# A change to a kernel

A Trainium2 kernel in raw Bass. Each change is traced through the code before it is run; then its result is given, and at the end why.

## The inputs

From the reference program:

~~~python
kernel_name = 'mk_xattn_ffn_d4_seqx_r8_7e9906'
~~~

The reference program's inputs, by name, type and shape:

~~~text
x: float32 [8, 128, 256]
ctx_2048: float32 [8, 128, 256]
L0_xattn_ln_w: float32 [256]
L0_xattn_ln_b: float32 [256]
L0_xattn_wq: float32 [2048, 256]
L0_xattn_wq_scale: float32 []
L0_xattn_q_in_scale: float32 [256]
L0_xattn_wqx: float32 [2048, 256]
L0_xattn_wqx_scale: float32 []
L0_xattn_qx_in_scale: float32 [256]
L0_xattn_wk: float32 [1024, 256]
L0_xattn_wk_scale: float32 []
L0_xattn_k_in_scale: float32 [256]
L0_xattn_wv: float32 [1024, 256]
L0_xattn_wv_scale: float32 []
L0_xattn_v_in_scale: float32 [256]
L0_xattn_w_kv_x: float32 [2048, 256]
L0_xattn_qln_w: float32 [128]
L0_xattn_qln_b: float32 [128]
L0_xattn_kln_w: float32 [128]
L0_xattn_kln_b: float32 [128]
L0_xattn_qxln_w: float32 [128]
L0_xattn_qxln_b: float32 [128]
L0_xattn_kxln_w: float32 [128]
L0_xattn_kxln_b: float32 [128]
L0_xattn_wproj: float32 [256, 4096]
L0_xattn_proj_w_scale: float32 []
L0_xattn_proj_in_scale: float32 []
L0_xattn_proj_smooth: float32 [4096]
L0_ffn_gate_weight: float32 [32, 256]
L0_ffn_gate_up_proj: float32 [32, 192, 256]
L0_ffn_down_proj: float32 [32, 256, 96]
L0_ffn_layer_alpha: float32 []
L1_xattn_q_w: float32 [256, 2048]
L1_xattn_q_b: float32 [2048]
L1_xattn_k_w: float32 [256, 2048]
L1_xattn_k_b: float32 [2048]
L1_xattn_v_w: float32 [256, 2048]
L1_xattn_v_b: float32 [2048]
L1_xattn_ki_w: float32 [256, 2048]
L1_xattn_ki_b: float32 [2048]
L1_xattn_vi_w: float32 [256, 2048]
L1_xattn_vi_b: float32 [2048]
L1_xattn_o_w: float32 [2048, 256]
L1_xattn_o_b: float32 [256]
L1_xattn_nq_s: float32 [2048]
L1_xattn_nkt_s: float32 [2048]
L1_xattn_nki_s: float32 [2048]
L1_ffn_Wr: float32 [256, 8]
L1_ffn_br: float32 [8]
L1_ffn_Wd: float32 [8, 256, 16]
L1_ffn_bd: float32 [8, 16]
L1_ffn_Wu: float32 [8, 16, 256]
L1_ffn_bu: float32 [8, 256]
L2_xattn_Wh: float32 [2, 128, 128]
L2_xattn_wg_w: float32 [256, 256]
L2_xattn_wo_w: float32 [256, 256]
L2_xattn_gn_gamma: float32 [256]
L2_xattn_gn_beta: float32 [256]
L2_ffn_w1: float32 [1024, 256]
L2_ffn_w2: float32 [256, 1024]
L3_xattn_Wq: float32 [256, 2048]
L3_xattn_Wk: float32 [256, 512]
L3_xattn_Wv: float32 [256, 512]
L3_xattn_Wo: float32 [2048, 256]
L3_xattn_q_norm_w: float32 [128]
L3_xattn_k_norm_w: float32 [128]
L3_ffn_gate_w: float32 [8, 256]
L3_ffn_w1: float32 [8, 256, 176]
L3_ffn_w2: float32 [8, 176, 256]
L3_ffn_w3: float32 [8, 256, 176]
L3_ffn_sw1: float32 [256, 176]
L3_ffn_sw2: float32 [176, 256]
L3_ffn_sw3: float32 [256, 176]
~~~

## The kernel

This version passes the check below. Parts that the changes do not touch are left out, as marked.

~~~python
from contextlib import ExitStack, contextmanager
import concourse.bass as bass
import numpy as np
from concourse import mybir
from concourse.alu_op_type import AluOpType as ALU
F32 = mybir.dt.float32
F32R = mybir.dt.float32r
BF16 = mybir.dt.bfloat16
U16 = mybir.dt.uint16
ACT = mybir.ActivationFunctionType
X = mybir.AxisListType.X
P = 128
TILES = 8
D = 256
KC = D // P
BANK = 512
HU = BANK // P
# ... lines 18 to 22 left out
EARLY, FIRST_UP = 2, 3
# ... lines 24 to 32 left out
    def sem(self, name):
        return self.nc.alloc_semaphore(name=name)
# ... lines 35 to 62 left out
    at, start = {}, 0
    for name, n in list(VECTORS.items()) + [(s, 1) for s in SCALARS]:
        at[name] = (start, n)
# ... lines 66 to 101 left out
def token_moments(v, res, src, tiles):
    v.drain()
    for i, t in enumerate(tiles):
        v.bn_stats(res.stats[:, i, :], tile_of(src, t))
    v.drain()
    for i, t in enumerate(tiles):
        v.bn_aggr(res.moments[:, t, :], res.stats[:, i, :])
    v.drain()
def march(vts, steps, work):
    last = max(s for _, due in work for s in due)
    for g in range(vts * steps + last):
        for function, due in work:
            for k, s in enumerate(due):
                b, left = divmod(g - s, steps)
# ... lines 116 to 118 left out
    def __init__(self, mem, name, per_tile, before=0):
        self.sem = mem.sem(name)
        self.per_tile, self.before = per_tile, before
    def at(self, b, count):
        return b * self.per_tile + count - self.before
    def wait(self, eng, value):
        if value > 0:
            eng.wait_ge(self.sem, value)
def layer0_attention(nc, top, res, w, before):
    PASSES, VTS = 2, 2 * TILES
    UNITS = [("k", 0), ("q", 0), ("k", 1), ("q", 1), ("v", 0), ("q", 2), ("v", 1), ("q", 3)]
    STEPS = len(UNITS)
    NORMED = [i for i, unit in enumerate(UNITS) if unit[0] != "v"]
    PLAIN = [i for i, unit in enumerate(UNITS) if unit[0] == "v"]
    QUERY = [i for i, unit in enumerate(UNITS) if unit[0] == "q"]
# ... lines 134 to 137 left out
    with phase_memory(nc, "l0a") as mem:
# ... lines 139 to 279 left out
        def _(pe):
# ... lines 281 to 289 left out
            def project(b, i):
# ... lines 291 to 293 left out
                if G >= 3:
                    pb, pi = divmod(G - 3, STEPS)
# ... lines 296 to 310 left out
                else:
# ... lines 312 to 314 left out
                    for c in range(KC):
                        for n, part in enumerate(parts):
# ... lines 317 to 350 left out
            def project_out(b, a):
# ... lines 352 to 355 left out
                for h in range(HU):
                    for n, part in enumerate(wp):
# ... lines 358 to 371 left out
            def first_up(k):
# ... lines 373 to 379 left out
                n, up = divmod(k, 2)
# ... lines 381 to 390 left out
        def _(v):
# ... lines 392 to 401 left out
            for i, (scale, weight) in enumerate((("qx", "wqx"), ("q", "wq"), ("k", "wk"), ("v", "wv"))):
# ... lines 403 to 405 left out
            for p, name in enumerate(("qxln", "qln")):
                for i, part in enumerate("wb"):
# ... lines 408 to 445 left out
            def low(n):
                kind, u, core = chunk_kind(n)
                v.wait_ge(w_high, n + 1)
                cols = slice(u * BANK, (u + 1) * BANK)
# ... lines 450 to 468 left out
            def quantise(b, i):
                b += 1
                core, t = divmod(b, TILES)
# ... lines 472 to 475 left out
                part = slice(i * D, (i + 1) * D)
# ... lines 477 to 498 left out
            def round_mixed(b, a):
                mixed.wait(v, mixed.at(b, a + 1))
                mixed_taken.wait(v, mixed_taken.at(b, a))
                first = a * HU if b >= TILES else 16 + a * HU
                v.tensor_tensor(y16[:].rearrange("p (h n) -> p h n", h=HU), heads(mix_bank),
                                along(inv_smooth[:, first:first + HU], P), ALU.mult).then_inc(mixed_read.sem, 1)
                split(y16[:], m16[:], BANK, lambda: cat_done.wait(v, cat_done.at(b, a))).then_inc(cat_split.sem, 1)
            def add_to_x(b, _):
                projected_out.wait(v, projected_out.at(b, NA))
                xt = res.x[:, b % TILES, :]
                v.scalar_tensor_tensor(xt, out_bank[:, 0:D], out_scale[:, 0:1], xt, ALU.mult, ALU.add)\
# ... lines 510 to 545 left out
        def _(act):
# ... lines 547 to 557 left out
            def high(n):
                kind, u, core = chunk_kind(n)
                cols = slice(u * BANK, (u + 1) * BANK)
# ... lines 561 to 572 left out
            def out_high(p, a):
# ... lines 574 to 576 left out
                rows_of = slice(a * HU, (a + 1) * HU)
                act.activation(wp[0][:, rows_of, :], raw_p[:, rows_of, :], ACT.Copy).then_inc(p_high, 1)
# ... lines 579 to 647 left out
        def _(g):
# ... lines 649 to 658 left out
            def quantise(b, i):
# ... lines 660 to 665 left out
                part = slice(i * D, (i + 1) * D)
# ... lines 667 to 678 left out
            def out_low(p, a):
                g.wait_ge(p_high, p * NA + a + 1)
                rows_of = slice(a * HU, (a + 1) * HU)
                g.tensor_tensor(wp[1][:, rows_of, :], raw_p[:, rows_of, :], wp[0][:, rows_of, :].bitcast(F32),
# ... lines 683 to 695 left out
class Gate:
    def __init__(self, mem, res, name, n, weights, norm, bank):
        self.res, self.n, self.weights, self.norm, self.bank = res, n, weights, norm, bank
# ... lines 699 to 718 left out
    def softmax(self, v, bias=None):
        v.wait_ge(self.logits_made, 1)
        logits = self.view()
        if bias is not None:
# ... lines 723 to 733 left out
    def share(self, v, values, out, floor=None):
        v.tensor_reduce(self.row[0][:], values, X, ALU.add)
        v.drain()
        if floor is not None:
# ... lines 738 to 755 left out
    def top_two(self, v):
        first, second, rest, scratch = (w[:] for w in self.work)
        self.first_largest(v, self.probs[:], first, scratch)
        v.scalar_tensor_tensor(rest, first, -2.0, self.probs[:], ALU.mult, ALU.add)
        v.drain()
        self.first_largest(v, rest, second, scratch)
        v.tensor_tensor(first, first, second, ALU.add)
        v.drain()
        v.tensor_tensor(scratch, first, self.probs[:], ALU.mult)
        v.drain()
        return scratch
def layer0_experts(nc, top, res, w, bias, before):
    E, NCH, INTER = 32, 24, 96
    HALVES, HALF = 2, 4 * P
    NF = HALVES * NCH
    LAG = 10
    DEEP = LAG + 1
# ... lines 773 to 780 left out
    NEXT_ROWS, NEXT = [NCH + LAG + 3, NCH + LAG + 4], [NCH + LAG + 5, NCH + LAG + 6]
# ... lines 782 to 787 left out
    with phase_memory(nc, "l0f") as mem:
# ... lines 789 to 794 left out
        product = mem.sb("product", [DEEP, HALF])
        hidden = mem.sb("hidden", [2, HALF])
# ... lines 797 to 821 left out
        hidden_done = Steady(mem, "l0f_hidden_done", 1)
# ... lines 823 to 829 left out
        gate_banks, up_banks, late_bank, down_banks = res.banks[0:2], res.banks[2:4], res.banks[5], res.banks[6:8]
        w_gate, w_up, w_down, w_route = (res.place["l0_" + k] for k in ("e_gate", "e_up", "e_down", "route"))
        block = mem.ctx.enter_context(nc.Block())
        @block.sync
        def _(sp):
            wide = E * 96 // PIECES
            for i in range(PIECES):
                cols = slice(i * wide, (i + 1) * wide)
# ... lines 838 to 840 left out
        def _(pe):
# ... lines 842 to 878 left out
            def up_products(n, _):
                h, j = divmod(n, NCH)
# ... lines 881 to 885 left out
                for bank, weights in ((gate_banks[n % 2], w_gate), (up_banks[n % 2], w_up)):
                    if weights is w_up and n < FIRST_UP:
                        weights = res.first_up
                    elif weights is w_up and h == 0 and (j == FIRST_UP or j % (NCH // PIECES) == 0):
                        pe.wait_ge(up_loaded[j // (NCH // PIECES)], 16)
# ... lines 891 to 894 left out
            def down_products(n, _):
                h, j = divmod(n, NCH)
                hidden_done.wait(pe, hidden_done.at(n, 1))
# ... lines 898 to 901 left out
                for t in range(4):
                    mm = pe.matmul(down_banks[t // 2][:, (t % 2) * D:(t % 2 + 1) * D], hidden[:, n % 2, t * P:(t + 1) * P],
                                   w_down[:, j, :], start=(j == 0 and t % 2 == 0), stop=(j == NCH - 1),
                                   skip_group_check=True)
                mm.then_inc(down_made.sem, 1)
            march(NF, 1, [(once(LOGITS, gate_logits), [0]), (up_products, [0]), (once(TURN_WEIGHTS, turn_weights), [0]),
                          (once(PAIRS, turn_later), [0]), (down_products, [LAG + 1]),
                          (once(NEXT, turn_next), [0])])
            product_done.wait(pe, product_done.at(NF - 1, 1))
# ... lines 911 to 915 left out
        def _(act):
# ... lines 917 to 940 left out
            def spread_weights(n, _):
                h, j = divmod(n, NCH)
                if j == 0:
                    act.wait_ge(weights_out, 16 * (h + 1))
                hidden_done.wait(act, hidden_done.at(n - RING, 1))
                row = j * P
                while row < (j + 1) * P:
                    e = row // INTER
                    rows_of = min((e + 1) * INTER, (j + 1) * P) - row
                    act.dma_start(spread[row - j * P:row - j * P + rows_of, n % RING, :],
                                  res.l0_weights[e:e + 1, h * HALF:(h + 1) * HALF].broadcast_to([rows_of, HALF]))\
                       .then_inc(spread_in[n % RING], 16)
                    row += rows_of
# ... lines 954 to 959 left out
            march(NF, 1, [(silu_of, [0]), (once(KEPT, keep_logits), [0]), (once(SHIFT, exponentials), [0]),
# ... lines 961 to 963 left out
        def _(v):
            def token_rows(tiles):
                for t in tiles:
# ... lines 967 to 971 left out
            def normalise(values, out, floor=None):
                v.tensor_reduce(row[0][:], values, X, ALU.add)
                v.drain()
                if floor is not None:
# ... lines 976 to 1046 left out
            def multiply(n, _):
                silu_done.wait(v, silu_done.at(n, 1))
                hidden_done.wait(v, hidden_done.at(n - DEEP, 1))
                v.tensor_tensor(product[:, n % DEEP, :], silu[:, n % 2, :], up_banks[n % 2][:], ALU.mult)\
                 .then_inc(product_done.sem, 1)
            def weigh(n, _):
                v.wait_ge(spread_in[n % RING], 32 * (n // RING + 1))
                down_made.wait(v, down_made.at(n - 2, 1))
                v.tensor_tensor(hidden[:, n % 2, :], product[:, n % DEEP, :], spread[:, n % RING, :], ALU.mult)\
                 .then_inc(hidden_done.sem, 1)
            def add_to_x(h):
                down_made.wait(v, down_made.at((h + 1) * NCH - 1, 1))
                for k in range(2):
                    xt = res.x[:, 4 * h + 2 * k:4 * h + 2 * k + 2, :].rearrange("p a n -> p (a n)")
                    v.tensor_tensor(xt, xt, down_banks[k][:], ALU.add).then_inc(x_done, 1)
# ... lines 1062 to 1072 left out
            march(NF, 1, [(weigh, [LAG]), (multiply, [0]), (once(SHIFT, shift_logits), [0]),
# ... lines 1074 to 1076 left out
                          (once(SPLIT, finish_weights), [0]), (once([NCH - 1, NF - 1], add_to_x), [LAG + 1]),
# ... lines 1078 to 1102 left out
def layer1_attention(nc, top, res, w, bias, before):
    EPS, PAIR = 1e-6, 2 * P
    PAIRS, GROUPS, NU, NA, HALF = TILES // 2, 4, 8, 8, 4 * P
    PERIODS = PAIRS + 1
    STEPS = 24
# ... lines 1108 to 1117 left out
    ring_units = sorted([(s, 1, ("k", u)) for u, s in enumerate(KEYS)] + [(s, 1, ("q", u)) for u, s in enumerate(QUERIES)]
                        + [(s, 1, ("v", u)) for u, s in enumerate(VALUES)]
# ... lines 1120 to 1125 left out
    last_units = [unit for _, unit in sorted([(s, ("k3", t)) for t, s in enumerate(L3_KEYS)]
                                             + [(s, ("v3", t)) for t, s in enumerate(L3_VALUES)]
                                             + [(s, ("t3", t)) for t, s in enumerate(L3_TURNED)]
                                             + [(s, ("k2", n)) for n, s in enumerate(L2_KEYS)])]
    with phase_memory(nc, "l1a") as mem:
# ... lines 1131 to 1257 left out
        def _(pe):
            def project(kind, p, u):
# ... lines 1260 to 1269 left out
                elif kind == "v":
                    g, tt = divmod(u, 2)
# ... lines 1272 to 1341 left out
            def project_l2_keys(p, n):
                if p < PAIRS:
                    return
                h, half = divmod(n, 2)
# ... lines 1346 to 1350 left out
            def score(period, j):
                p, (g, tt) = period - 1, divmod(j, 2)
# ... lines 1353 to 1372 left out
            def mix(period, j):
                p, (g, tt) = period - 1, divmod(j, 2)
# ... lines 1375 to 1383 left out
            def project_out(period, j):
                p, (g, tt) = period - 1, divmod(j, 2)
# ... lines 1386 to 1392 left out
                for h in range(HU):
                    mm = pe.matmul(out_bank[:, tt * D:(tt + 1) * D], mixed_t[:, j % 2, h * P:(h + 1) * P],
                                   weights["o"][:, g * HU + h, :], start=(j == 0 and h == 0),
                                   stop=(g == GROUPS - 1 and h == HU - 1), skip_group_check=True)
# ... lines 1397 to 1404 left out
        def _(v):
# ... lines 1406 to 1433 left out
            def keep_values(p, u):
                if p == PAIRS:
                    return
                g, tt = divmod(u, 2)
# ... lines 1438 to 1512 left out
            def add_to_x(period, _):
# ... lines 1514 to 1517 left out
                xt = res.x[:, 2 * p:2 * p + 2, :]
                v.tensor_tensor(xt, xt, bias.rows["o"].unsqueeze(1).broadcast_to([P, 2, D]), ALU.add)
                v.drain()
                v.tensor_tensor(xt, xt, out_bank[:].rearrange("p (a n) -> p a n", a=2), ALU.add).then_inc(x_done.sem, 1)
# ... lines 1522 to 1543 left out
        def _(act):
# ... lines 1545 to 1603 left out
            def keep_l2_keys(p, n):
                if p == PAIRS:
                    h, half = divmod(n, 2)
# ... lines 1607 to 1637 left out
            def query_rstd(p, _):
                if p < PAIRS:
                    q_var_ready.wait(g, q_var_ready.at(p, 1))
                    g.tensor_tensor(q_rstd[:], q_var[:], res.minus_half[:, 0:2], ALU.pow).then_inc(q_rstd_ready.sem, 1)
            def l3_key_rstd(p, t):
                if p == PAIRS:
                    l3_var_ready.wait(g, t + 1)
                    l3_rows_normed.wait(g, t - 1)
                    g.tensor_tensor(l3_rstd[:, t % 2, :], l3_var[:, t % 2, :], res.minus_half[:, 0:HU], ALU.pow)\
                     .then_inc(l3_rstd_ready.sem, 1)
            def scale_probs(period, j):
                p = period - 1
                if p < 0:
                    return
                inv_ready.wait(g, inv_ready.at(p, j + 1))
                pr = heads(probs[:, j % 2, :])
                g.tensor_tensor(pr, pr, along(row_inv[:, j, :], P), ALU.mult).then_inc(probs_ready.sem, 1)
            def f_token_rstd(period, _):
                if period == PAIRS:
                    g.wait_ge(f_var_ready, 1)
                    g.tensor_tensor(res.f_rstd[:, 0:F_TILES], res.f_var[:, 0:F_TILES], res.minus_half[:, 0:F_TILES], ALU.pow)\
                     .then_inc(f_rstd_ready, 1)
            march(PERIODS, STEPS, [(scale_probs, later(SCORE, 2)), (f_token_rstd, [STEPS - 8]), (key_rstd, later(KEY_SUM, 1)),
                                   (query_rstd, later(QUERY_SUM, 1)), (add_keys, KEYS), (add_queries, QUERIES),
                                   (l3_key_rstd, L3_KEYS)])
def layer3(nc, top, res, w, out):
    EPS = 1e-6
    NA, STEPS = 4, 8
    UNIT = [0, 2, 4, 6]
    NORM = [5]
    E, WIDTH, HALVES, HALF = 8, 176, 2, 4 * P
    TOTAL, RING = (E + 1) * WIDTH, 4
    CHUNKS = [(c, min(P, TOTAL - c)) for c in range(0, TOTAL, P)]
    NCH = len(CHUNKS)
    NF = HALVES * NCH
    SIDE = P // 2
    FIRST_UP = TILES * STEPS - 1
    DOWN, DEEP = 7, 8
    VTS = (FIRST_UP + NF + DOWN) // STEPS + 1
    F_VAR = [(t + 2) * STEPS + 1 for t in range(TILES - 2)] + [65, 69]
    F_ROWS = [(t + 2) * STEPS + 3 for t in range(TILES - 2)] + [66, 70]
    F_TURN = [(t + 2) * STEPS + 4 for t in range(TILES - 2)] + [67, 71]
# ... lines 1680 to 1686 stand in the diff
        keys, values = res.l3_keys, res.l3_values
        rows = mem.sb("rows", [2, D])
        xn_t, q_rows, squares = res.l3_xn_t, res.l3_q_rows, res.l3_squares
        q_t = mem.sb("q_t", [2, BANK])
        probs = mem.sb("probs", [2, BANK])
        probs_t = mem.sb("probs_t", [2, BANK])
        mixed_t = mem.sb("mixed_t", [2, BANK])
        stats = mem.sb("stats", [6])
        moments = mem.sb("moments", [2, 2])
        token_var = mem.sb("token_var", [2])
        token_rstd = mem.sb("token_rstd", [2])
        q_var = mem.sb("q_var", [2, HU])
        q_scale = mem.sb("q_scale", [NA, HU])
        neg_max = mem.sb("neg_max", [2, HU])
        exp_bias = mem.sb("exp_bias", [2, HU])
        row_sum = mem.sb("row_sum", [2, HU])
        row_inv = mem.sb("row_inv", [2, HU])
        f_xn_t = mem.sb("f_xn_t", [KC, TILES * P])
        f_rows = mem.sb("f_rows", [2, D])
        f_moments = mem.sb("f_moments", [TILES, 2])
        f_var = mem.sb("f_var", [2])
        f_rstd = mem.sb("f_rstd", [2])
        weight = mem.sb("weight", [4, E + 1])
        weight_t = mem.sb("weight_t", [TILES * P])
        spread = mem.sb("spread", [RING, HALF])
        silu = mem.sb("silu", [2, HALF])
        product = mem.sb("product", [2, HALF])
        logits = mem.sb("logits", [4, E])
        shares = mem.sb("shares", [4, E])
        first, second, rest, scratch = (mem.sb(f"gate_work{i}", [4, E]) for i in range(4))
        row = [mem.sb(f"gate_row{i}", [4]) for i in range(2)]
        f_var_ready = Steady(mem, "l3f_var_ready", 1)
        f_rstd_ready = Steady(mem, "l3f_rstd_ready", 1)
        f_rows_ready = Steady(mem, "l3f_rows_ready", 1)
        f_rows_turned = Steady(mem, "l3f_rows_turned", 1)
        f_xn_ready = Steady(mem, "l3f_xn_ready", 1)
        logits_made = Steady(mem, "l3f_logits_made", 1)
        logits_kept = Steady(mem, "l3f_logits_kept", 1)
        shifted = Steady(mem, "l3f_shifted", 1)
        gate_exp_done = Steady(mem, "l3f_gate_exp_done", 1)
        weight_ready = Steady(mem, "l3f_weight_ready", 1)
        weight_turned = Steady(mem, "l3f_weight_turned", 1)
        weight_t_ready = Steady(mem, "l3f_weight_t_ready", 1)
        weights_out = mem.sem("l3f_weights_out")
        up_made = Steady(mem, "l3f_up_made", 1)
        silu_done = Steady(mem, "l3f_silu_done", 1)
        spread_in = [mem.sem(f"l3f_spread_in{i}") for i in range(RING)]
# ... lines 1734 to 1739 stand in the diff
        rows_ready = Steady(mem, "l3a_rows_ready", 1, 1)
        rows_turned = Steady(mem, "l3a_rows_turned", 1, 1)
        xn_ready = Steady(mem, "l3a_xn_ready", 1, 1)
        projected = Steady(mem, "l3a_projected", NA, EARLY_QUERIES)
        rows_kept = Steady(mem, "l3a_rows_kept", NA, 1)
        squared = Steady(mem, "l3a_squared", NA, 1)
        var_ready = Steady(mem, "l3a_var_ready", NA)
        scale_ready = Steady(mem, "l3a_scale_ready", NA)
        turned = Steady(mem, "l3a_turned", NA, 1)
        q_kept = Steady(mem, "l3a_q_kept", NA)
        scored = Steady(mem, "l3a_scored", NA)
        bias_ready = Steady(mem, "l3a_bias_ready", NA)
        exp_done = Steady(mem, "l3a_exp_done", NA)
        inv_ready = Steady(mem, "l3a_inv_ready", NA)
        probs_ready = Steady(mem, "l3a_probs_ready", NA)
        probs_turned = Steady(mem, "l3a_probs_turned", NA)
        probs_t_ready = Steady(mem, "l3a_probs_t_ready", NA)
        mixed = Steady(mem, "l3a_mixed", NA)
        mixed_t_ready = Steady(mem, "l3a_mixed_t_ready", NA)
        projected_out = Steady(mem, "l3a_projected_out", NA)
        x_done = Steady(mem, "l3a_x_done", 1)
        q_bank, turn_bank, score_bank = res.banks[0:2], res.banks[2], res.banks[3:5]
        probs_bank, mix_bank, out_bank = res.banks[5], res.banks[6], res.banks[7]
        w_q, w_o = res.place["l3_w_q"], res.place["l3_w_o"]
        w_gate_up, w_down, w_route = (res.place["l3_" + k] for k in ("e_gate_up", "e_down", "route"))
        gate_banks, up_banks, late_bank, down_banks = res.banks[0:2], res.banks[2:4], res.banks[5], res.banks[6:8]
        hidden = [view(res.wa, start + i * HALF, HALF) for start in (16384, 22528) for i in range(DEEP // 2)]
        def f_bank(t):
            return turn_bank if t < TILES - 2 else late_bank
        def gate_bank(h):
            return turn_bank if h == 0 else late_bank
        def rows_of(j):
            m = CHUNKS[j][1]
            return slice(0, P) if m == P else slice(SIDE, SIDE + m)
        def experts_of(j):
            col, m = CHUNKS[j]
            edges = [col] + [c for c in range(0, TOTAL, WIDTH) if col < c < col + m] + [col + m]
            return [(a // WIDTH, rows_of(j).start + a - col, rows_of(j).start + b - col) for a, b in zip(edges, edges[1:])]
        def spread_after(n):
            return 32 * len([i for i in range(n % RING, n + 1, RING) if len(experts_of(i % NCH)) == 2]) \
                + 16 * len([i for i in range(n % RING, n + 1, RING) if len(experts_of(i % NCH)) == 1])
        def chunk_at(b, k):
            n = b * STEPS + k - FIRST_UP
            return n if 0 <= n < NF else None
        def attention(function, made=0):
            def of_tile(b, k):
                if b < TILES and not (b == 0 and k < made):
                    function(b, k)
            return of_tile
        def once(steps, function):
            def at_step(b, k):
                if b * STEPS + k in steps:
                    function(steps.index(b * STEPS + k))
            return at_step
        every = range(STEPS)
# ... lines 1795 to 1805 stand in the diff
                if j == 0:
                    weight_t_ready.wait(sp, weight_t_ready.at(h, 1))
                    sp.dma_start(res.l3_weights[:, half], weight_t[0:E + 1, half]).then_inc(weights_out, 16)
                    sp.wait_ge(weights_out, 16 * (h + 1))
                hidden_done.wait(sp, hidden_done.at(n - RING, 1))
                for e, first, last in experts_of(j):
                    sp.dma_start(spread[first:last, n % RING, :],
# ... lines 1813 to 1821 stand in the diff
                t = b + 1
                if t == TILES:
                    return
                rows_ready.wait(pe, rows_ready.at(t, 1))
                if b >= 0:
                    q_kept.wait(pe, q_kept.at(b, 3))
                for c in range(KC):
                    mm = pe.transpose(turn_bank[:, c * P:(c + 1) * P], rows[:, t % 2, c * P:(c + 1) * P], res.ident[:])
                mm.then_inc(rows_turned.sem, 1)
            def project(b, a):
                if a == 0:
                    xn_ready.wait(pe, xn_ready.at(b, 1))
                rows_kept.wait(pe, rows_kept.at(b, a - 1))
                for c in range(KC):
                    mm = pe.matmul(q_bank[a % 2][:], xn_t[:, b % 2, c, :], w_q[:, c, a * BANK:(a + 1) * BANK],
                                   start=(c == 0), stop=(c == KC - 1))
                mm.then_inc(projected.sem, 1)
            def turn(b, a):
                rows_kept.wait(pe, rows_kept.at(b, a + 1))
                q_kept.wait(pe, q_kept.at(b, a))
                if a == 0:
                    xn_ready.wait(pe, xn_ready.at(b, 1))
                if a == 3:
                    xn_ready.wait(pe, xn_ready.at(min(b + 1, TILES - 1), 1))
                if a == 1 and b == TILES - 1:
                    weight_t_ready.wait(pe, weight_t_ready.at(0, 1))
                if a == 2 and 2 <= b:
                    f_xn_ready.wait(pe, f_xn_ready.at(b - 2, 1))
                for h in range(HU):
                    mm = pe.transpose(turn_bank[:, h * P:(h + 1) * P], q_rows[:, a % 2, h * P:(h + 1) * P], res.ident[:])
                mm.then_inc(turned.sem, 1)
            def score(b, a):
                q_kept.wait(pe, q_kept.at(b, a + 1))
                exp_done.wait(pe, exp_done.at(b, a - 1))
                for h in range(HU):
                    mm = pe.matmul(score_bank[a % 2][:, h * P:(h + 1) * P], q_t[:, a % 2, h * P:(h + 1) * P],
                                   keys[:, b, a * P:(a + 1) * P], start=True, stop=True)
                mm.then_inc(scored.sem, 1)
            def turn_probs(b, a):
                probs_ready.wait(pe, probs_ready.at(b, a + 1))
                probs_t_ready.wait(pe, probs_t_ready.at(b, a))
                for h in range(HU):
# ... lines 1864 to 1892 left out
                f_xn_ready.wait(pe, f_xn_ready.at(4 * h + 3, 1))
                if h == 0:
                    pe.wait_ge(res.loaded["l3_route"], 16)
                for t in range(4):
                    for c in range(KC):
                        mm = pe.matmul(gate_bank(h)[:, D + t * E:D + (t + 1) * E], f_xn_t[:, c, (4 * h + t) * P:(4 * h + t + 1) * P],
                                       w_route[:, c, :], start=(c == 0), stop=(c == KC - 1))
                mm.then_inc(logits_made.sem, 1)
            def turn_weights(h):
                weight_ready.wait(pe, weight_ready.at(h, 1))
                if h == 0:
                    q_kept.wait(pe, q_kept.at(TILES - 1, 1))
                for t in range(4):
                    mm = pe.transpose(gate_bank(h)[0:E + 1, t * P:(t + 1) * P], weight[:, t, :], res.ident[:])
                mm.then_inc(weight_turned.sem, 1)
            def up_products(b, k):
                n = chunk_at(b, k)
                if n is None:
                    return
                h, j = divmod(n, NCH)
                col, m = CHUNKS[j]
                if n == 0:
                    pe.wait_ge(res.loaded["l3_e_gate_up"], 16)
                    rows_kept.wait(pe, rows_kept.at(TILES - 1, NA - 1))
                if n == 1:
                    rows_kept.wait(pe, rows_kept.at(TILES - 1, NA))
                if j == 0:
                    f_xn_ready.wait(pe, f_xn_ready.at(4 * h + 3, 1))
                silu_done.wait(pe, silu_done.at(n - 2, 1))
                hidden_done.wait(pe, hidden_done.at(n - 2, 1))
                if m < P:
                    for c in range(KC):
                        mm = pe.matmul(gate_banks[n % 2][:], w_gate_up[:, c, 2 * col:2 * col + P],
                                       f_xn_t[:, c, h * HALF:(h + 1) * HALF], start=(c == 0), stop=(c == KC - 1))
                    mm.then_inc(up_made.sem, 1)
                    return
                for i, bank in enumerate((gate_banks[n % 2], up_banks[n % 2])):
                    if i == 1 and n == 0:
                        q_kept.wait(pe, q_kept.at(TILES - 1, NA))
                    if i == 1 and n == 1:
                        exp_done.wait(pe, exp_done.at(TILES - 1, NA - 1))
                    for c in range(KC):
# ... lines 1935 to 1946 stand in the diff
                    mixed_t_ready.wait(pe, mixed_t_ready.at(TILES - 1, NA))
                    x_done.wait(pe, x_done.at(TILES - 1, 1))
# ... lines 1949 to 1957 stand in the diff
            project(0, 2)
            score(0, 1)
            turn_probs(0, 0)
            project(0, 3)
            march(VTS, STEPS, [(attention(score, 2), later(UNIT, 2)), (attention(turn_probs, 1), later(UNIT, 4)),
                               (attention(turn, 2), later(UNIT, 1)), (attention(mix), later(UNIT, 5)),
                               (attention(project, NA), UNIT), (once(F_TURN, f_turn_rows), every),
# ... lines 1965 to 1970 stand in the diff
                t = b + 1
                if t == TILES:
                    return
                i = t % 2
                v.drain()
                v.bn_stats(stats[:], res.x[:, t, :])
                v.drain()
                v.bn_aggr(moments[:, i, :], stats[:])
                v.drain()
                token_rstd_ready.wait(v, token_rstd_ready.at(t, 0))
                v.tensor_scalar(token_var[:, i:i + 1], moments[:, i, 1:2], 1e-5, None, ALU.add).then_inc(token_var_ready.sem, 1)
            def token_rows(b, _):
                t = b + 1
                if t == TILES:
                    return
                i = t % 2
                token_rstd_ready.wait(v, token_rstd_ready.at(t, 1))
                rows_turned.wait(v, rows_turned.at(t - 1, 0))
                v.tensor_scalar(rows[:, i, :], res.x[:, t, :], moments[:, i, 0:1], token_rstd[:, i:i + 1],
                                ALU.subtract, ALU.mult).then_inc(rows_ready.sem, 1)
            def keep_rows(b, a):
                projected.wait(v, projected.at(b, a + 1))
                turned.wait(v, turned.at(b, a - 1))
                squared.wait(v, squared.at(b, a - 1))
                v.tensor_copy(q_rows[:, a % 2, :], q_bank[a % 2][:]).then_inc(rows_kept.sem, 1)
            def variance(b, a):
                squared.wait(v, squared.at(b, a + 1))
                scale_ready.wait(v, scale_ready.at(b, a - 1))
                v.tensor_reduce(q_var[:, a % 2, :], squares[:], X, ALU.add).then_inc(var_ready.sem, 1)
            def keep_queries(b, a):
                turned.wait(v, turned.at(b, a + 1))
                scored.wait(v, scored.at(b, a - 1))
                v.tensor_copy(q_t[:, a % 2, :], turn_bank[:]).then_inc(q_kept.sem, 1)
            def row_max(b, a):
                scored.wait(v, scored.at(b, a + 1))
                scale_ready.wait(v, scale_ready.at(b, a + 1))
                exp_done.wait(v, exp_done.at(b, a - 1))
                v.tensor_reduce(neg_max[:, a % 2, :], heads(score_bank[a % 2]), X, ALU.max, negate=True)
                v.drain()
                v.tensor_tensor(exp_bias[:, a % 2, :], neg_max[:, a % 2, :], q_scale[:, a, :], ALU.mult)\
                 .then_inc(bias_ready.sem, 1)
            def row_inverse(b, a):
# ... lines 2013 to 2015 left out
            def add_to_x(b, _):
                projected_out.wait(v, projected_out.at(b, NA))
                xt = res.x[:, b, :]
                v.tensor_tensor(xt, xt, out_bank[:, 0:D], ALU.add).then_inc(x_done.sem, 1)
# ... lines 2020 to 2036 left out
                v.tensor_tensor(scratch[:], scratch[:], res.rank[:, 0:E].unsqueeze(1).broadcast_to([P, 4, E]), ALU.mult)
                v.drain()
                v.tensor_reduce(row[1][:], scratch[:], X, ALU.max)
                v.drain()
                v.tensor_tensor(chosen, scratch[:], along(row[1][:], E), ALU.is_equal)
                v.drain()
            def shift_logits(h):
                logits_kept.wait(v, logits_kept.at(h, 1))
                v.tensor_reduce(row[0][:], logits[:], X, ALU.max, negate=True)
                v.drain()
                v.tensor_tensor(logits[:], logits[:], along(row[0][:], E), ALU.add).then_inc(shifted.sem, 1)
            def share_gates(h):
                gate_exp_done.wait(v, gate_exp_done.at(h, 1))
                v.tensor_reduce(row[0][:], shares[:], X, ALU.add)
                v.drain()
                v.reciprocal(row[1][:], row[0][:])
                v.drain()
                v.tensor_tensor(shares[:], shares[:], along(row[1][:], E), ALU.mult)
                v.drain()
            def choose_first(h):
                first_largest(shares[:], first[:])
                v.scalar_tensor_tensor(rest[:], first[:], -2.0, shares[:], ALU.mult, ALU.add)
                v.drain()
            def choose_second(h):
                first_largest(rest[:], second[:])
                v.tensor_tensor(first[:], first[:], second[:], ALU.add)
                v.drain()
                weight_turned.wait(v, weight_turned.at(h, 0))
                v.tensor_tensor(weight[:, :, 0:E], first[:], shares[:], ALU.mult)
                v.memset(weight[:, :, E:E + 1], 1.0)
                v.drain()
            def finish_weights(h):
                v.engine_nop().then_inc(weight_ready.sem, 1)
            def multiply(b, k):
                n = chunk_at(b, k)
                if n is None:
                    return
                r = rows_of(n % NCH)
                up_bank = up_banks[n % 2] if r.start == 0 else gate_banks[n % 2]
                silu_done.wait(v, silu_done.at(n, 1))
                v.tensor_tensor(product[r, n % 2, :], silu[r, n % 2, :], up_bank[r, :], ALU.mult)
                v.drain()
# ... lines 2079 to 2084 stand in the diff
                    xt = res.x[:, 4 * h + 2 * k:4 * h + 2 * k + 2, :].rearrange("p a n -> p (a n)")
                    v.tensor_tensor(xt, xt, down_banks[k][:], ALU.add).then_inc(f_x_done.sem, 1)
            variance(0, 0)
            keep_queries(0, 0)
            keep_rows(0, 1)
            march(VTS, STEPS, [(attention(row_max), later(UNIT, 2)), (attention(keep_queries, 1), later(UNIT, 1)),
                               (attention(row_inverse), later(UNIT, 3)), (attention(keep_rows, 2), UNIT),
                               (attention(variance, 1), UNIT), (attention(token_variance), [1]),
                               (attention(token_rows), [3]), (attention(add_to_x), [UNIT[-1] + 7]),
                               (once(F_VAR, f_variance), every), (once(F_ROWS, f_token_rows), every),
                               (once(SHIFT, shift_logits), every), (once(SHARE, share_gates), every),
# ... lines 2096 to 2101 stand in the diff
                t = b + 1
                if t == TILES:
                    return
                rows_turned.wait(act, rows_turned.at(t, 1))
                projected.wait(act, projected.at(t - 1, 0))
                act.activation(xn_t[:, t % 2, :, :], turn_bank[:, 0:D].rearrange("p (c n) -> p c n", c=KC), ACT.Copy)\
                   .then_inc(xn_ready.sem, 1)
            def square(b, a):
                rows_kept.wait(act, rows_kept.at(b, a + 1))
                var_ready.wait(act, var_ready.at(b, a))
                act.activation(squares[:, :, 0:P], heads(q_rows[:, a % 2, :]), ACT.Square).then_inc(squared.sem, 1)
            def exponentials(b, a):
                bias_ready.wait(act, bias_ready.at(b, a + 1))
                probs_turned.wait(act, probs_turned.at(b, a - 1))
                inv_ready.wait(act, inv_ready.at(b, a - 1))
                for h in range(HU):
                    done = act.activation(probs[:, a % 2, h * P:(h + 1) * P], score_bank[a % 2][:, h * P:(h + 1) * P],
                                          ACT.Exp, scale=q_scale[:, a, h:h + 1], bias=exp_bias[:, a % 2, h:h + 1],
                                          accum_out=row_sum[:, a % 2, h:h + 1])
                done.then_inc(exp_done.sem, 1)
            def keep_probs(b, a):
                probs_turned.wait(act, probs_turned.at(b, a + 1))
                mixed.wait(act, mixed.at(b, a - 1))
                act.activation(probs_t[:, a % 2, :], probs_bank[:], ACT.Copy).then_inc(probs_t_ready.sem, 1)
            def keep_mixed(b, a):
                mixed.wait(act, mixed.at(b, a + 1))
                projected_out.wait(act, projected_out.at(b, a - 1))
                act.activation(mixed_t[:, a % 2, :], mix_bank[:], ACT.Copy).then_inc(mixed_t_ready.sem, 1)
            def keep_logits(h):
                logits_made.wait(act, logits_made.at(h, 1))
                act.activation(logits[:].rearrange("p t e -> p (t e)"), gate_bank(h)[:, D:D + 4 * E], ACT.Copy)                   .then_inc(logits_kept.sem, 1)
            def keep_weights(h):
                weight_turned.wait(act, weight_turned.at(h, 1))
                act.activation(weight_t[0:E + 1, h * HALF:(h + 1) * HALF], gate_bank(h)[0:E + 1, :], ACT.Copy).then_inc(weight_t_ready.sem, 1)
            def keep_f_xn(t):
                f_rows_turned.wait(act, f_rows_turned.at(t, 1))
                act.activation(f_xn_t[:, :, t * P:(t + 1) * P], f_bank(t)[:, 0:D].rearrange("p (c n) -> p c n", c=KC),
                               ACT.Copy).then_inc(f_xn_ready.sem, 1)
            def gate_exponentials(h):
                shifted.wait(act, shifted.at(h, 1))
                act.activation(shares[:], logits[:], ACT.Exp).then_inc(gate_exp_done.sem, 1)
            def silu_of(b, k):
                n = chunk_at(b, k)
                if n is None:
                    return
                r, m = rows_of(n % NCH), CHUNKS[n % NCH][1]
                up_made.wait(act, up_made.at(n, 1))
                hidden_done.wait(act, hidden_done.at(n - 2, 1))
# ... lines 2150 to 2183 left out
class TernaryWeights:
    EPS = 1e-5
    def __init__(self, mem, res):
        self.res = res
# ... lines 2188 to 2197 left out
    def sum_squares(self, act, squares):
        for i, key in enumerate(("l2_w1", "l2_w2")):
# ... lines 2200 to 2223 left out
def layer1_adapters_to_layer2(nc, top, res, w, ternary, loads, late_loads):
    E, ANNEALED = 8, 3.0 * (1.0 - 1 / 625)
# ... lines 2226 to 2229 left out
    HALVES, HALF, PAIRS, WIDE = 2, 4 * P, TILES // 2, 2 * P
    NEXT_MOMENTS, NEXT_ROWS, NEXT_XN, NEXT_KEEP = 3, 4, 5, 7
    NEXT_TURN, NEXT_PROJECT, NEXT_QUERIES = 6, [7, 11], 9
    with phase_memory(nc, "mid") as mem:
        f_xn_t, f_rows, k_t = view(res.wb, 0, KC, TILES * P), res.f_rows, res.l2_keys
        relu, hidden, weight_t = (view(res.wb, start, HALVES, HALF) for start in (5120, 2048, 3072))
# ... lines 2236 to 2240 left out
        f_var, f_rstd, LAST = res.f_var, res.f_rstd, slice(TILES - 2, TILES)
# ... lines 2242 to 2290 left out
        hidden_done = mem.sem("mid_hidden_done")
        up_made = mem.sem("mid_up_made")
        f_x_done = mem.sem("mid_f_x_done")
# ... lines 2294 to 2338 left out
        w_down, w_up, w_route = (res.place[k] for k in ("l1_f_down", "l1_f_up", "l1_route"))
# ... lines 2340 to 2347 left out
        value_parts = [(h, half) for half in range(HALVES) for h in range(2)]
# ... lines 2349 to 2367 left out
        def _(pe):
# ... lines 2369 to 2390 left out
            def down(h):
                if h == 0:
                    pe.wait_ge(res.loaded["l1_f_down"], 16)
                for c in range(KC):
                    mm = pe.matmul(wide_banks[h][:], w_down[:, c, :], f_xn_t[:, c, h * HALF:(h + 1) * HALF],
                                   start=(c == 0), stop=(c == KC - 1))
                mm.then_inc(down_made, 1)
            def project_values(n):
                h, half = value_parts[n]
                if n == 0:
                    pe.wait_ge(f_x_done, PAIRS)
# ... lines 2402 to 2419 left out
            def up(p):
                h = p // 2
                pe.wait_ge(hidden_done, h + 1)
                if p >= 2:
                    pe.wait_ge(f_x_done, p - 1)
                for i in range(2):
                    out = up_banks[p % 2][:, i * D:(i + 1) * D]
                    at = ((2 * p + i) % 4) * P
                    pe.matmul(out, hidden[:, h, at:at + P], w_up[:, 0, :], start=True, stop=False)
                    mm = pe.matmul(out, weight_t[:, h, at:at + P], up_bias[:], start=False, stop=True)
                mm.then_inc(up_made, 1)
            def turn_rows(p):
                pe.wait_ge(rows_ready, p + 1)
                if p < 2:
                    pe.wait_ge(hidden_done, 2)
# ... lines 2435 to 2458 left out
            def scores(p):
# ... lines 2460 to 2462 left out
                for h in range(2):
                    for t in (2 * p, 2 * p + 1):
                        mm = pe.matmul(score_bank[:, h * P:(h + 1) * P], k_t[:, h, t * P:(t + 1) * P],
                                       q_t[:, h, t * P:(t + 1) * P], start=(h == 0 and t == 0),
                                       stop=(t == TILES - 1), skip_group_check=True)
# ... lines 2468 to 2572 left out
            for h in range(HALVES):
# ... lines 2574 to 2577 left out
            for h in range(HALVES):
# ... lines 2579 to 2632 left out
        def _(act):
# ... lines 2634 to 2643 left out
            for h in range(HALVES):
                act.wait_ge(down_made, h + 1)
                act.activation(relu[:, h, :], wide_banks[h][:], ACT.Relu, bias=res.col("L1_ffn_bd")).then_inc(relu_done, 1)
            for h in range(HALVES):
# ... lines 2648 to 2740 left out
        def _(v):
# ... lines 2742 to 2746 left out
            def add_pair(p):
                v.wait_ge(up_made, p + 1)
                xt = res.x[:, 2 * p:2 * p + 2, :].rearrange("p a n -> p (a n)")
                v.tensor_tensor(xt, xt, up_banks[p % 2][:], ALU.add).then_inc(f_x_done, 1)
                token_moments(v, res, res.x, [2 * p, 2 * p + 1])
                pair = slice(2 * p, 2 * p + 2)
# ... lines 2753 to 2757 left out
            v.tensor_scalar(f_var[:, LAST], res.moments[:, LAST, 1], 1e-5, None, ALU.add).then_inc(f_var_ready, 1)
# ... lines 2759 to 2765 left out
            for h in range(HALVES):
                v.wait_ge(relu_done, h + 1)
                v.wait_ge(spread, h + 1)
                v.tensor_tensor(hidden[:, h, :], relu[:, h, :], pair_banks[h][:], ALU.mult).then_inc(hidden_done, 1)
# ... lines 2770 to 2788 left out
            def mix_moments(p):
                tiles = (2 * p, 2 * p + 1)
                v.wait_ge(mix_made, p + 1)
                for t in tiles:
                    v.bn_stats(stats[:, t, :], mix_banks[p][:, (t % 2) * D:(t % 2 + 1) * D])
                v.drain()
                for t in tiles:
# ... lines 2796 to 2804 left out
            def add_to_x(p):
                v.wait_ge(out_made, p + 1)
                xt = res.x[:, 2 * p:2 * p + 2, :].rearrange("p a n -> p (a n)")
                v.tensor_tensor(xt, xt, out_banks[p % 2][:], ALU.add).then_inc(x_done, 1)
                token_moments(v, res, res.x, [2 * p, 2 * p + 1])
                pair = slice(2 * p, 2 * p + 2)
                v.tensor_scalar(in_var[:, pair], res.moments[:, pair, 1], T_EPS, None, ALU.add).then_inc(in_var_ready, 1)
            def round_in(p):
                pair, tiles = slice(2 * p, 2 * p + 2), (2 * p, 2 * p + 1)
# ... lines 2814 to 2823 left out
                for t in tiles:
# ... lines 2825 to 2893 left out
        def _(g):
            g.wait_ge(f_var_ready, 1)
            g.tensor_tensor(f_rstd[:, LAST], f_var[:, LAST], res.minus_half[:, LAST], ALU.pow).then_inc(f_rstd_ready, 1)
# ... lines 2897 to 2899 left out
            for p in range(PAIRS):
                pair = slice(2 * p, 2 * p + 2)
# ... lines 2902 to 2905 left out
            for p in range(PAIRS):
                pair = slice(2 * p, 2 * p + 2)
# ... lines 2908 to 2912 left out
            for p in range(PAIRS):
                pair = slice(2 * p, 2 * p + 2)
# ... lines 2915 to 2940 left out
def build(nc, w, out, phases):
    with ExitStack() as ctx:
        top = Memory(nc, ctx)
        res = Resident(top)
        res.loaded = {n: top.sem(n + "_loaded") for n in PLACES}
        res.place = {}
        place_all(res, "b")
        res.first_xn_t, res.first_up = view(res.wb, 6400, KC, 4 * P), view(res.wb, 7424, KC, FIRST_UP * P)
        if phases >= 1:
            def expert_loads(sp):
                loader(res, w, "l0_route", "l0_e_gate")(sp)
                sp.dma_start(res.first_up[:], w["l0_e_up"][:, :, 0:FIRST_UP * P]).then_inc(res.first_up_loaded, 16)
            layer0_attention(nc, top, res, w, expert_loads)
        res.wa = top.sb("weights_a", [24576])
        place_all(res, "a")
        res.l2_keys, res.f_rows = view(res.wb, 6144, 2, TILES * P), view(res.wa, 10240, TILES, D)
        res.l3_keys, res.l3_values = view(res.wa, 12288, TILES, BANK), view(res.wa, 18432, TILES, BANK)
# ... lines 2958 to 2967 left out
        res.l3_squares = top.sb("l3_squares", [HU, P + 1])
# ... lines 2969 to 3056 left out
~~~

## The check

Each version is built for the chip and then run in the instruction-level simulator with its race detector on. The run must end, and the outputs must be finite and agree with the reference within bounds. A version can fail by a data race, a semaphore race, a deadlock, NaN or inf, wrong values, a read of memory that it has not written, or a refusal by the build. The simulator fills memory that was never written with NaN and refuses most reads of bytes that still belong to an earlier tile. The race detector takes semaphore waits and drains, with what follows from them, as order. Queue order serves between TensorE's matmuls and transposes, except in the row-tile case below; on another engine it does not order a compute instruction's write after an earlier compute instruction's read, whatever the distance. It also counts as data races, when nothing orders them, two engines on one PSUM bank and 32-partition quadrant, reads included; two matmuls from different row tiles of one tiling mode into one bank and quadrant; and two Pool instructions in which different Q7 cores both read or both write the same 16 partitions, the cores being counted from each operand's start partition. A wait on an engine's compute instruction covers its earlier compute instructions. Most reads of SBUF or PSUM bytes last written under another tensor's name are refused, padding included.

## Change 1, to the kernel above

~~~diff
--- before.py
+++ after.py
@@ -1680,7 +1680,9 @@
     LOGITS = [F_TURN[4], 72]
     SHIFT, SHARE, FIRST, SECOND, SPLIT = [53, 72], [54, 73], [55, 73], [56, 74], [57, 74]
     TURN_WEIGHTS = [SPLIT[0] + 1, 75]
-    ADD = [FIRST_UP + (h + 1) * NCH - 1 + DOWN for h in range(HALVES)]
+    ADD = [FIRST_UP + NCH - 1 + DOWN]
+    LAST = NF - DOWN
+    LAST_TILES = [(0, 1), (2, 3)]
     def later(due, n):
         return [s + n for s in due]
     with phase_memory(nc, "l3a") as mem:
@@ -1734,6 +1736,8 @@
         hidden_done = Steady(mem, "l3f_hidden_done", 1)
         down_made = Steady(mem, "l3f_down_made", 1)
         f_x_done = Steady(mem, "l3f_x_done", 2)
+        last_down_made = mem.sem("l3f_last_down_made")
+        last_x_done = mem.sem("l3f_last_x_done")
         written = mem.sem("written")
         token_var_ready = Steady(mem, "l3a_token_var_ready", 1, 1)
         token_rstd_ready = Steady(mem, "l3a_token_rstd_ready", 1, 1)
@@ -1795,11 +1799,8 @@
         block = mem.ctx.enter_context(nc.Block())
         @block.sync
         def _(sp):
-            def store(h):
-                for k in range(2):
-                    f_x_done.wait(sp, f_x_done.at(h, k + 1))
-                    tiles = slice(4 * h + 2 * k, 4 * h + 2 * k + 2)
-                    sp.dma_start(out[:, tiles, :], res.x[:, tiles, :]).then_inc(written, 16)
+            def store(tiles):
+                sp.dma_start(out[:, tiles, :], res.x[:, tiles, :]).then_inc(written, 16)
             for n in range(NF):
                 h, j = divmod(n, NCH)
                 half = slice(h * HALF, (h + 1) * HALF)
@@ -1813,9 +1814,13 @@
                                  res.l3_weights[e:e + 1, half].broadcast_to([last - first, HALF]))\
                       .then_inc(spread_in[n % RING], 16)
                 if n == NCH + DOWN + RING - 1:
-                    store(0)
-            store(1)
-            sp.wait_ge(written, 16 * 2 * HALVES)
+                    for k in range(2):
+                        f_x_done.wait(sp, f_x_done.at(0, k + 1))
+                        store(slice(2 * k, 2 * k + 2))
+            for k, tiles in enumerate(LAST_TILES):
+                sp.wait_ge(last_x_done, k + 1)
+                store(slice(4 + tiles[0], 5 + tiles[-1]))
+            sp.wait_ge(written, 16 * (2 + len(LAST_TILES)))
         @block.tensor
         def _(pe):
             def turn_rows(b, _):
@@ -1935,12 +1940,17 @@
                         mm = pe.matmul(bank[:], w_gate_up[:, c, i * (NCH - 1) * P + col:i * (NCH - 1) * P + col + P], f_xn_t[:, c, h * HALF:(h + 1) * HALF],
                                        start=(c == 0), stop=(c == KC - 1))
                 mm.then_inc(up_made.sem, 1)
+            def down_product(n, t):
+                h, j = divmod(n, NCH)
+                r = rows_of(j)
+                return pe.matmul(down_banks[t // 2][:, (t % 2) * D:(t % 2 + 1) * D], hidden[n % DEEP][r, t * P:(t + 1) * P],
+                                 w_down[r, j, :], start=(j == 0 and t % 2 == 0), stop=(j == NCH - 1),
+                                 skip_group_check=True)
             def down_products(b, k):
                 n = chunk_at(b, k)
-                if n is None:
+                if n is None or n >= LAST:
                     return
                 h, j = divmod(n, NCH)
-                r = rows_of(j)
                 hidden_done.wait(pe, hidden_done.at(n, 1))
                 if n == 0:
                     pe.wait_ge(res.loaded["l3_e_down"], 16)
@@ -1949,9 +1959,7 @@
                 if j == 0:
                     f_x_done.wait(pe, f_x_done.at(h, 0))
                 for t in range(4):
-                    mm = pe.matmul(down_banks[t // 2][:, (t % 2) * D:(t % 2 + 1) * D], hidden[n % DEEP][r, t * P:(t + 1) * P],
-                                   w_down[r, j, :], start=(j == 0 and t % 2 == 0), stop=(j == NCH - 1),
-                                   skip_group_check=True)
+                    mm = down_product(n, t)
                 mm.then_inc(down_made.sem, 1)
             score(0, 0)
             turn(0, 1)
@@ -1965,6 +1973,12 @@
                                (once(LOGITS, gate_logits), every), (once(TURN_WEIGHTS, turn_weights), every),
                                (attention(turn_rows), NORM), (attention(project_out), later(UNIT, 6)),
                                (up_products, every), (down_products, later(every, DOWN))])
+            for tiles in LAST_TILES:
+                for n in range(LAST, NF):
+                    hidden_done.wait(pe, hidden_done.at(n, 1))
+                    for t in tiles:
+                        mm = down_product(n, t)
+                mm.then_inc(last_down_made, 1)
         @block.vector
         def _(v):
             def token_variance(b, _):
@@ -2079,6 +2093,13 @@
                 v.wait_ge(spread_in[n % RING], spread_after(n))
                 down_made.wait(v, down_made.at(n - DEEP, 1))
                 v.tensor_tensor(hidden[n % DEEP][r, :], product[r, n % 2, :], spread[r, n % RING, :], ALU.mult)                 .then_inc(hidden_done.sem, 1)
+            def last_add_to_x(k):
+                tiles = LAST_TILES[k]
+                v.wait_ge(last_down_made, k + 1)
+                xt = res.x[:, 4 + tiles[0]:5 + tiles[-1], :].rearrange("p a n -> p (a n)")
+                first = (tiles[0] % 2) * D
+                v.tensor_tensor(xt, xt, down_banks[tiles[0] // 2][:, first:first + len(tiles) * D], ALU.add)\
+                 .then_inc(last_x_done, 1)
             def f_add_to_x(h):
                 down_made.wait(v, down_made.at((h + 1) * NCH - 1, 1))
                 for k in range(2):
@@ -2096,6 +2117,8 @@
                                (once(FIRST, choose_first), every), (once(SECOND, choose_second), every),
                                (once(SPLIT, finish_weights), every), (multiply, later(every, 1)),
                                (once(ADD, f_add_to_x), every)])
+            for k in range(len(LAST_TILES)):
+                last_add_to_x(k)
         @block.scalar
         def _(act):
             def keep_xn(b, _):
~~~

### Trace

1. The diff, hunk by hunk.
- Constants: `ADD` keeps only the half-0 step; new `LAST = NF - DOWN`, `LAST_TILES = [(0, 1), (2, 3)]`.
- Two new semaphores, `last_down_made` and `last_x_done`.
- `store` takes a tile slice; the `f_x_done` wait moves to the callers.
- SP: half 0 is stored as before, half 1 waits on `last_x_done`; final `written` count rewritten.
- PE: the matmul into `down_banks` (banks 6, 7) becomes `down_product(n, t)`; `down_products` returns for `n >= LAST`.
- PE: the `t` loop calls the helper; `down_made` is incremented only for `n < LAST`.
- PE: a tail after `march` runs chunks `LAST..NF-1` for tiles (0,1), then (2,3).
- DVE: new `last_add_to_x` reads a down bank and writes `res.x`.
- DVE: two calls of it after `march`.

2. Numbers. `TOTAL = 9*176 = 1584 = 12*128 + 48`, so `NCH = 13`, `NF = 26`, `LAST = 19`, `FIRST_UP = 63`. `VTS = 96//8 + 1 = 13`. `ADD = [63+12+7] = [82]`. Chunk n goes up at step 63+n, is multiplied at 64+n and goes down at 70+n. The tail covers n = 19..25: h = 1, j = 6..12. Chunk 25 has m = 48 and rows 64..111.

3. `down_made` now stops at 19. Does any wait ask for more? `Steady.at(n, 1)` with `per_tile = 1` is n+1.
- `multiply`: `down_made.at(n - DEEP, 1)` is n-7. For n = 0..7 it is not positive and no wait is emitted; n = 15 waits for 8; n = 25 waits for 18, below 19.
- `f_add_to_x(0)`: `at(12, 1) = 13`, reached at PE step 82.
- `f_add_to_x(1)` would need 26, but `ADD` has one entry, so `once` only calls it with h = 0.
Every printed wait on this semaphore is within reach.

4. `f_x_done` now stops at 2. PE waits `f_x_done.at(h, 0) = 2h` at j == 0: nothing for n = 0, value 2 for n = 13. SP waits `at(0,1) = 1` and `at(0,2) = 2`, at n = 13+7+4-1 = 23. The old waits for 3 and 4 left with `store(1)`. No printed line asks for more than 2.

5. `hidden` slots. Do deferred reads meet an overwrite? Slots are `n % 8`: chunks 19..25 use 3, 4, 5, 6, 7, 0, 1, all distinct, and no chunk 26 or later exists to rewrite them. The writes themselves: `multiply(19)` overwrites the slot of chunk 11 after `down_made >= 12`; `multiply(25)` overwrites the slot of chunk 17 after `down_made >= 18`. Both earlier readers are below `LAST` and still increment. The second tail pass rereads the same seven slots, unchanged since their write. The tail read follows `hidden_done.wait(pe, hidden_done.at(n, 1))`, values 20..26. Chunk 25 reads only `rows_of(12)`, the rows `multiply` wrote.

6. Is there a wait cycle? The PE tail needs `hidden_done >= 26`, that is `multiply(25)`. This needs `silu_done` 26 (from `up_products(25)`, PE step 88, inside `march`), `spread_in[1]` and `down_made >= 18` (chunk 17, PE step 87). SP issues spread 25 after `hidden_done >= 22` and after the half-0 stores at n = 23, which need `f_x_done` 2 from DVE step 82, needing `down_made` 13 from PE step 82. None of these depends on the tail. `last_add_to_x` stands after DVE's `march`, and the last SP stores follow all spread DMAs. The chain runs one way: PE tail, DVE add, SP store.

7. Accumulation bits. For half 1, n = 13 issues `start=True` on t = 0 (bank 6) and t = 2 (bank 7). The Trainium skill, "PSUM — Partial Sum Buffer", states that such a matmul clears the written-bits of the whole bank, and that a matmul without the flag overwrites where the bit is clear and adds where it is set. So t = 1 and t = 3 overwrite at n = 13, and n = 14..18 add. In the tail j is 6..12, so `start` is never true and every matmul adds. The page warns against a second start in an open bank: `gate_bank(1)` and `late_bank` are bank 5, up and gate products use banks 0..3. The attention users of banks 6 and 7 lie partly in lines left out; their steps belong to tiles b < 8 and precede n = 0's waits on `mixed_t_ready` and `x_done`. Each tile still sums j = 0..12 in rising order, so the values equal the old ones.

8. PE against DVE in PSUM. `last_add_to_x(0)`: `first = 0`, reads `down_banks[0][:, 0:512]` (bank 6) after `last_down_made >= 1`. That increment sits on the last matmul of pass one (n = 25, t = 1), and a wait covers the engine's earlier instructions. Pass two runs meanwhile on t = 2, 3, with `t // 2 = 1`, bank 7 only. Different banks, and nothing writes bank 6 afterwards. `last_add_to_x(1)` reads bank 7 after value 2, the final matmul. One PSUM input, fp32, shape [128, 512] against `xt` of 2×256: legal.

9. Row tiles. Chunk 25 has 48 rows starting at partition 64, a smaller row tile than the 128-row chunks. In pass one, t = 0 and t = 1 of n = 25 both start at partition 64, one row tile, into bank 6. Chunks 19..24 before it use the full array, another tiling mode, and the rule names different row tiles of one mode. The new neighbour is pass two's n = 19, t = 2: full array and bank 7. Pass two ends the same way in bank 7. No two different row tiles of one mode write one bank.

10. `res.x` tiles 4..7. Slices: k = 0 gives 4:6, k = 1 gives 6:8, disjoint, so the two adds need no drain. Earlier DVE accesses to these tiles include the attention `add_to_x` write and the feed-forward row reads (`f_token_rows`, body left out), last at step 70. Is the new write ordered after them? `last_down_made` follows PE's wait on `hidden_done` 26, a DVE instruction of step 89, which covers all earlier DVE instructions. The order rests on a semaphore, not on queue distance.

11. Stores and counts. `store(slice(4, 6))` follows `last_x_done >= 1`, `store(slice(6, 8))` follows 2; half 0 stores 0:2 and 2:4. All eight tiles go out once. `written` gets four increments of 16, and the single wait is 16×(2+2) = 64, the full total, so partial counts cannot meet it. Both new semaphores have one incrementing engine, in order, and waits of 1 and 2. Two added semaphores are small growth; the total cannot be formed from the printed lines.

12. Weighing. The shortened `down_made` and `f_x_done` counts still meet every printed wait, the deferred `hidden` slots are never rewritten, and the sums are unchanged. The riskiest new access is DVE reading bank 6 while PE continues; `v.wait_ge(last_down_made, k + 1)` closes it, together with pass two writing bank 7 alone. The remaining doubt lies in lines left out and in the semaphore count. The version should pass.

Verdict before the run: it passes the check (chance of passing: 90 in 100).

### Result

The version passed the check. It also gave the right result on a Trainium2 chip.

## Why change 1 passed

A near version failed with a data race:

~~~text
PsumBankConflict: PSUM bank conflict (core 0): DVE READ(bank7) and the earlier PE WRITE(bank7) both use PSUM bank 7, partitions 0-31, and nothing orders them: the earlier instruction is PE instruction #4594 and engine DVE is only synchronized with PE instructions through #4588.
Prior Instruction I-14998 :  PE Matmult wait:S[l3f_hidden_done]>=25 out=[dt.float32@bank7_set+256:[[512, 128], [1, 256]]] in=[dt.float32@all_weights_a_set+11008:[[24576, 128], [1, 256]], dt.float32@all_weights_a_set+16768:[[24576, 128], [1, 128]]] start_tensor_calc=False stop_tensor_calc=False tile_size=(128, 128) tile_position=(0, 0) 
[cut]
~~~

From that version to this one:

~~~diff
--- before.py
+++ after.py
@@ -1683,5 +1683,5 @@
     ADD = [FIRST_UP + NCH - 1 + DOWN]
     LAST = NF - DOWN
-    LAST_TILES = [(0, 1), (2,), (3,)]
+    LAST_TILES = [(0, 1), (2, 3)]
     def later(due, n):
         return [s + n for s in due]
~~~

The easiest place to break is the tail, where VectorE reads a down bank while TensorE is still multiplying. `LAST_TILES = [(0, 1), (2, 3)]` keeps it right: `down_product` writes `down_banks[t // 2]`, so each group owns one whole bank. After `v.wait_ge(last_down_made, k + 1)` with k = 0, VectorE reads bank 6 and TensorE writes only bank 7. With k = 1, no matmul remains.

The rule: two engines on one PSUM bank and quadrant need an order, even on disjoint columns. The message applies it, and the Trainium skill, "PSUM — Partial Sum Buffer", states the same for trn2, where it raises a collision error.

The near version split the second group into `(2,), (3,)`. Both tiles land in bank 7, at columns 0..255 and 256..511. `last_add_to_x(1)` reads tile 2 once `last_down_made` reaches 2, while the pass for tile 3 still writes the bank. The message fits: `I-14998` writes `bank7_set+256`, which is t = 3, and waits `l3f_hidden_done>=25`, which is n = 24. It is PE instruction #4594, and VectorE is synchronized only through #4588. The gap of six equals chunks 19..24. The read is not named beyond "DVE READ(bank7)"; the count places it at `last_add_to_x(1)`, since #4588 is then the last matmul of the `(2,)` group, the one that brings `last_down_made` to 2.

The trace in hindsight. Step 8 decided it: the second pass has `t // 2 = 1`, so TensorE stays in bank 7 while VectorE reads bank 6. Steps 7 and 10 rested in part on left-out lines (the attention users of banks 6 and 7, the body of `f_token_rows`), and step 11 could not form the semaphore total. The pass settles these doubts for the check, and the run on the chip gave the right result.

To carry over. When the tail of a matmul accumulation is split into groups so that evacuation overlaps the remaining matmuls, map each group to its PSUM bank and check that no later group writes a bank and quadrant that another engine is already reading; disjoint columns do not suffice.
